# A change to a kernel

A Trainium2 kernel in Tile for eight cores. Each change is traced through the code before it is run; then its result is given, and at the end why.

## The inputs

From the reference program:

~~~python
kernel_name = 'mk_xattn_seq_d1_seqx_r4_669047'
~~~

The reference program's inputs, by name, type and shape, before any split over the cores:

~~~text
x: bfloat16 [32, 256, 320]
ctx_2048: bfloat16 [32, 120, 512]
fside_S_0: bfloat16 [256]
L0_xattn_W_q: bfloat16 [320, 320]
L0_xattn_W_k: bfloat16 [512, 320]
L0_xattn_W_v: bfloat16 [512, 320]
L0_xattn_W_k_ip: bfloat16 [512, 320]
L0_xattn_W_v_ip: bfloat16 [512, 320]
L0_xattn_W_out: bfloat16 [320, 320]
L0_xattn_b_out: bfloat16 [320]
~~~

## The kernel

This version passes the check below. Parts that the changes do not touch are left out, as marked.

~~~python
import numpy as np
import concourse.bass as bass
from concourse import mybir
from concourse.kernels.custom_comms.operand import get_peer_info
from concourse.libnrt import PhysicalAddress, logical_to_physical_core_id
AF = mybir.ActivationFunctionType
ALU = mybir.AluOpType
AX = mybir.AxisListType
BF = mybir.dt.bfloat16
F32 = mybir.dt.float32
NB, S, C, T, TX, E, H = 4, 256, 320, 120, 116, 512, 20
def input_shard_spec():
    c = ("core_a", "core_b", "hbm")
    return {"x": (c, None, None), "ctx_2048": (c, None, None)}
def _const_tables():
    p = np.arange(128)
    tab = np.zeros((128, 34), np.float32)
    for hl in range(8):
        tab[:, hl * 4 : 4 + hl * 4] = (p // 16 == hl)[:, None]
    tab[:, 32] = (p % 32) < 16
    tab[:, 33] = (p % 32) >= 16
    return tab
def kernel(tc, ins, outs):
# ... lines 24 to 29 left out
    tab_d = nc.inline_tensor(_const_tables(), name="tab")
    ET = mybir.EngineType
    LO, HI = float(2.0**-60), float(2.0**60)
    LAST = NB - 1
    with (
        tc.sbuf_pool(name="const", bufs=1) as cp,
        tc.sbuf_pool(name="pp", bufs=12) as ppool,
        tc.sbuf_pool(name="small", bufs=2) as sm,
        tc.psum_pool(name="psS", bufs=2) as psS,
        tc.psum_pool(name="psU", bufs=2) as psU,
        tc.psum_pool(name="psW", bufs=2) as psW,
    ):
        tab = cp.tile([128, 34], F32, name="tabs")
        hm = tab[:, 0:32]
        idn = cp.tile([128, 128], BF, name="idn")
        ones = cp.tile([128, 128], BF, name="ones")
        xs = cp.tile([128, 8, 384], BF, name="xs")
        ctxs = cp.tile([128, NB, E], BF, name="ctxs")
        Wq = cp.tile([128, 3, 384], BF, name="Wq")
        Wk = cp.tile([128, 4, 384], BF, name="Wk")
        Wv = cp.tile([128, 4, C], BF, name="Wv")
        Wki = cp.tile([128, 4, 384], BF, name="Wki")
        Wvi = cp.tile([128, 4, 384], BF, name="Wvi")
        Wo = cp.tile([128, 3, C], BF, name="Wo")
        Wpc = cp.tile([128, NB, C], BF, name="Wpc")
        bob = cp.tile([128, C], BF, name="bob")
        msk = cp.tile([128, 2], BF, name="msk")
        mh = cp.tile([128, 1], F32, name="mh")
        msk32 = cp.tile([128, 2], F32, name="msk32")
        xT = cp.tile([128, NB, 3, S], BF, name="xT")
        qT = cp.tile([128, NB, 3, S], BF, name="qT")
        ctxT = cp.tile([128, NB, 4, T], BF, name="ctxT")
        kE = cp.tile([128, NB, 3, TX], BF, name="kE")
        kO = cp.tile([128, NB, 3, TX], BF, name="kO")
        G = cp.tile([128, NB, T], BF, name="G")
        V = cp.tile([128, NB, H, 21], BF, name="V")
        rnip = cp.tile([128, 16], F32, name="rnip")
        ipx = cp.tile([16, E], BF, name="ipx")
        ipT = cp.tile([128, 4, 16], BF, name="ipT")
        kipb = cp.tile([128, 3, NB, 32], BF, name="kipb")
        vipb = cp.tile([128, 3, NB, 80], BF, name="vipb")
        aip = cp.tile([128, NB, 2, 80], F32, name="aip")
        comb = [cp.tile([128, 2, 512], BF, name=f"comb{i}") for i in range(2)]
        res = cp.tile([128, 8, C], BF, name="res")
        gath = cp.tile([128, NB, 7, 2 * C], BF, name="gath")
        rmx = cp.tile([128, 2, 2, H], F32, name="rmx")
        rmn = cp.tile([128, 2, 2, H], F32, name="rmn")
        good = cp.tile([128, 4 * H], BF, name="good")
        goodb = cp.tile([128, 4 * H], BF, name="goodb")
        flag = cp.tile([1, 1], F32, name="flag")
        flags = cp.tile([1, 8], F32, name="flags")
        fsum = cp.tile([1, 1], F32, name="fsum")
        fint = cp.tile([1, 1], mybir.dt.int32, name="fint")
        xsf = xs[:].rearrange("p q c -> p (q c)")[:, 0 : 8 * C]
        res2 = xsf.rearrange("p (q c) -> p q c", c=C)
        gath2 = cp.tile([128, 7, 8 * C], BF, name="gath2")
        def kview(w):
            return w[:, :].rearrange("(k p) c -> p k c", p=128)
        def load_x(b, eng):
            eng.dma_start(
                out=xs[:, 2 * b : 2 * b + 2, 0:C],
                in_=x[b].rearrange("(st p) c -> p st c", p=128),
            )
# ... lines 93 to 99 left out
        warm = cp.tile([128, 512], BF, name="warm")
# ... lines 101 to 139 left out
        for cb in comb:
# ... lines 141 to 144 left out
        def wtile(shape, dt, name):
            return psW.tile(shape, dt, name=name, tag="W")
        def utile(shape, dt, name):
            return psU.tile(shape, dt, name=name, tag="U")
        def prep_ctxT(b):
            ct = wtile([128, 4, 128], BF, "ct")
            for k in range(4):
                nc.tensor.transpose(
                    ct[:, k, 0:T], ctxs[0:T, b, k * 128 : (k + 1) * 128], idn[0:T, 0:T]
                )
            yield
            nc.scalar.copy(ctxT[:, b, :, :], ct[:, :, 0:T])
        def prep_xT(b):
            xt = wtile([128, 3, S], BF, "xt")
            for k in range(3):
                for st in range(2):
                    nc.tensor.transpose(
                        xt[:, k, st * 128 : (st + 1) * 128],
                        xs[:, 2 * b + st, k * 128 : (k + 1) * 128],
                        idn[:],
                    )
            yield
            nc.vector.tensor_copy(xT[:, b, :, :], xt[:])
        def prep_q(b, js, eng="act"):
            qp = wtile([128, 2, S], F32, "qp")
            for i, j in enumerate(js):
                for k in range(3):
                    nc.tensor.matmul(
                        qp[:, i, :],
                        lhsT=Wq[:, k, j * 128 : (j + 1) * 128],
                        rhs=xT[:, b, k, :],
                        start=k == 0,
                        stop=k == 2,
                    )
            yield
            dst = qT[:, b, js[0] : js[-1] + 1, :]
            if eng == "act":
                nc.scalar.mul(dst, qp[:, 0 : len(js), :], 0.25)
            else:
                nc.vector.tensor_scalar(dst, qp[:, 0 : len(js), :], 0.25, None, op0=ALU.mult)
        def prep_kG(b, js=(0, 1, 2), withG=True, split=False):
            kp = wtile([128, 4, 128], F32, "kp")
            n = len(js)
# ... lines 188 to 216 left out
        def prep_vc(b):
            nc.gpsimd.tensor_tensor(
                V[0:TX, b, :, 17:21],
                G[0:TX, b, TX:T].unsqueeze(1).to_broadcast([TX, H, 4]),
                rnip[0:TX, 4 * b : 4 * b + 4].unsqueeze(1).to_broadcast([TX, H, 4]),
                op=ALU.mult,
            )
            yield
        def prep_v(b):
            vp = wtile([128, 512], F32, "vp")
            for k in range(4):
                nc.tensor.matmul(
                    vp[0:TX, 0:C],
                    lhsT=ctxT[:, b, k, 0:TX],
                    rhs=Wv[:, k, :],
                    start=k == 0,
                    stop=k == 3,
                )
            yield
            nc.scalar.copy(
                V[0:TX, b, :, 0:16], vp[0:TX, 0:C].rearrange("p (h d) -> p h d", d=16)
            )
        def prep_rnip():
            junk = sm.tile([16, E], BF, name="junk", bufs=1)
            n2 = sm.tile([16, 1], F32, name="n2", bufs=1)
            nc.scalar.activation(junk[:], ipx[:], AF.Square, accum_out=n2[:])
            rn = sm.tile([16, 1], F32, name="rn", bufs=1)
            nc.vector.tensor_scalar(n2[:], n2[:], 1e-24, None, op0=ALU.max)
            nc.gpsimd.tensor_tensor(rn[:], n2[:], mh[0:16], op=ALU.pow)
            dg = sm.tile([16, 16], F32, name="dg", bufs=1)
# ... lines 247 to 249 left out
            on32 = sm.tile([16, 128], F32, name="on32", bufs=1)
# ... lines 251 to 256 left out
        def prep_ipT():
            it = wtile([128, 4, 16], BF, "it")
            for k in range(4):
                nc.tensor.transpose(
                    it[:, k, :], ipx[:, k * 128 : (k + 1) * 128], idn[0:16, 0:16]
                )
            yield
            nc.vector.tensor_copy(ipT[:], it[:])
        def prep_ip(which):
            W = (Wki, Wvi)[which]
# ... lines 267 to 277 left out
            for j in range(3):
# ... lines 279 to 295 left out
                )
        def prep_wa(b):
            wp = wtile([128, 512], F32, "wp")
            for j in range(3):
                kk = 128 if j < 2 else 64
                nc.tensor.matmul(
                    wp[0:80, 0:C],
                    lhsT=vipb[0:kk, j, b, :],
                    rhs=Wo[0:kk, j, :],
                    start=j == 0,
                    stop=j == 2,
                )
            for st in range(2):
                for j in range(3):
                    n = 32 if j < 2 else 16
                    o = C + st * 80 + j * 32
                    nc.tensor.matmul(
                        wp[:, o : o + n],
                        lhsT=qT[:, b, j, st * 128 : (st + 1) * 128],
                        rhs=kipb[:, j, b, 0:n],
                        start=True,
                        stop=True,
                    )
            yield
            nc.scalar.copy(Wpc[0:80, b, :], wp[0:80, 0:C])
            nc.scalar.copy(
                aip[:, b, :, :], wp[:, C : C + 160].rearrange("p (s f) -> p s f", s=2)
            )
        def heat(n, mk=None):
            hp = (mk or utile)([128, 512], F32, "hp")
            for _ in range(n):
                nc.tensor.matmul(
                    hp[:], lhsT=warm[:, 0:128], rhs=warm[:], start=True, stop=True
                )
        Pa, Wa, Pt, St, Sp = {}, {}, {}, {}, {}
# ... lines 331 to 345 left out
        def unit_S(b, u):
            sp = psS.tile([128, 2, 2, S], F32, name="sp", tag="S")
            if b < LAST or u == 2:
                uu = 4 if b == LAST else u
                for pr in range(2):
                    for i in range(2):
                        slot = 2 * uu + i
                        j, rg = slot // 4, 32 * (slot % 4)
                        nc.tensor.matmul(
                            sp[0:TX, i, pr, :],
                            lhsT=(kE, kO)[pr][rg : rg + 32, b, j, :],
                            rhs=qT[rg : rg + 32, b, j, :],
                            start=True,
                            stop=True,
                        )
            else:
                st, r0 = u // 3, 2 * ((u % 3) % 2)
                for jj in range(2):
                    for pr in range(2):
                        for i in range(2):
                            rg = 32 * (r0 + i)
                            nc.tensor.matmul(
                                sp[0:TX, i, jj, pr * 128 : pr * 128 + 128],
                                lhsT=(kE, kO)[pr][rg : rg + 32, b, jj, :],
                                rhs=qT[rg : rg + 32, b, jj, st * 128 : st * 128 + 128],
                                start=True,
                                stop=True,
                            )
            Sp[b, u] = sp
        def unit_exp(b, u):
            P = ppool.tile([128, 4, S], BF, name="P")
            po = P[0:TX]
            if b < LAST or u == 2:
                po = po.rearrange("p (i r) s -> p i r s", r=2)
            else:
                po = po.rearrange("p (i r) s -> p i r s", i=2)
            nc.scalar.activation(po, Sp[b, u][0:TX], AF.Exp)
            Pt[b, u] = P
            for h, st, ix in unit_heads(b, u):
                Pa[b, h, st] = P[(slice(0, TX),) + ix[1:]]
        def unit_U(b, u, heads=None):
            P = Pt[b, u]
            W = ppool.tile([128, 4, S], BF, name="W", bufs=10)
            for i in range(2):
                up = psU.tile([128, 2, S], F32, name="up", tag="U")
                nc.tensor.matmul(
                    up[0:TX],
                    lhsT=G[0:TX, b, 0:TX],
                    rhs=P[0:TX, 2 * i : 2 * i + 2, :],
                    start=True,
                    stop=True,
                )
                nc.vector.tensor_tensor(
                    W[0:TX, 2 * i : 2 * i + 2, :],
                    up[0:TX],
                    P[0:TX, 2 * i : 2 * i + 2, :],
                    op=ALU.mult,
                )
            for h, st, ix in heads or unit_heads(b, u):
                Wa[b, h, st] = W[(slice(0, TX),) + ix[1:]]
        def new_stats(b):
            for nm, sh in (("lu", [128, 2, 2, H]), ("rq", [128, 2, H]),
                           ("g", [128, 2, H, 4]), ("gm", [128, 2, H]), ("es", [128, 2, H])):
                St[b, nm] = sm.tile(sh, F32, name=nm)
        def pv_mm(b, pv, st, hs):
            for h in hs:
                nc.tensor.matmul(
                    pv[:, h * 22 : h * 22 + 21],
                    lhsT=Pa[b, h, st],
                    rhs=V[0:TX, b, h, :],
                    start=True,
                    stop=True,
                )
                nc.tensor.matmul(
                    pv[:, h * 22 + 21 : h * 22 + 22],
                    lhsT=Wa[b, h, st],
                    rhs=ones[0:TX, 0:1],
                    start=True,
                    stop=True,
                )
        def norms(b, pvv, ss, pool, later=False):
            lu, rq = St[b, "lu"], St[b, "rq"]
            rl, qm = lu[:, 0, ss, :], lu[:, 1, ss, :]
            rq = rq[:, ss, :]
            nc.vector.tensor_scalar(qm, pvv[:, :, :, 21], 1e-38, None, op0=ALU.max)
            if pool:
                nc.gpsimd.tensor_tensor(
                    rq, qm, mh[:].unsqueeze(2).to_broadcast([128, ss.stop - ss.start, H]), op=ALU.pow
                )
            else:
                nc.scalar.activation(rq, qm, AF.Ln)
                nc.scalar.activation(rq, rq, AF.Exp, scale=-0.5)
            nc.vector.reciprocal(rl, pvv[:, :, :, 16])
            def fin():
                nc.vector.scalar_tensor_tensor(
                    rq, in0=rl, scalar=1e12, in1=rq, op0=ALU.mult, op1=ALU.min
                )
            if later:
                return fin
            fin()
        def fin_pv(b, st):
            if st == 0:
                new_stats(b)
                St[b, "pvs"] = sm.tile([128, 2, 440], F32, name="pvs")
            pv = wtile([128, 512], F32, "pv")
            pv_mm(b, pv, st, range(H))
            yield
            nc.scalar.copy(St[b, "pvs"][:, st, :], pv[:, 0:440])
        def fin_st1(b, pool=False):
            norms(b, St[b, "pvs"][:].rearrange("p s (h e) -> p s h e", e=22), slice(0, 2), pool)
            check_acc(b)
            yield
        def fin_st2(b, eng):
            lu, rq, g = (St[b, nm] for nm in ("lu", "rq", "g"))
            pvv = St[b, "pvs"][:].rearrange("p s (h e) -> p s h e", e=22)
            eng.tensor_tensor(
                g[:], pvv[:, :, :, 17:21], rq[:].unsqueeze(3).to_broadcast([128, 2, H, 4]), op=ALU.mult
            )
            gf = g[:].rearrange("p s h n -> p s (h n)")
            eng.tensor_tensor(gf, gf, aip[:, b, :, :], op=ALU.add)
            for st in range(2):
                nc.gpsimd.tensor_tensor(
                    comb[b % 2][:, st, 0:C].rearrange("p (h d) -> p h d", d=16),
                    pvv[:, st, :, 0:16],
                    lu[:, 0, st, :].unsqueeze(2).to_broadcast([128, H, 16]),
                    op=ALU.mult,
                )
            yield
        def fin_ch1b(b, eng):
            g, gm = St[b, "g"], St[b, "gm"]
            nc.vector.tensor_reduce(gm[:], g[:], axis=AX.X, op=ALU.max)
            eng.tensor_tensor(
                g[:], g[:], gm[:].unsqueeze(3).to_broadcast([128, 2, H, 4]), op=ALU.subtract
            )
            yield
        def check_acc(b):
            lu = St[b, "lu"]
            nc.vector.tensor_tensor(rmx[:], rmx[:], lu[:], op=ALU.max)
            nc.vector.tensor_tensor(rmn[:], rmn[:], lu[:], op=ALU.min)
        def fin_ch1(b, eng, ss=slice(0, 2)):
            g, gm = St[b, "g"][:, ss], St[b, "gm"][:, ss]
            gf = g.rearrange("p s h n -> p s (h n)")
            eng.tensor_tensor(gf, gf, aip[:, b, ss, :], op=ALU.add)
            yield
            nc.vector.tensor_reduce(gm, g, axis=AX.X, op=ALU.max)
            eng.tensor_tensor(
                g, g, gm.unsqueeze(3).to_broadcast([128, ss.stop - ss.start, H, 4]), op=ALU.subtract
            )
        def fin_ch2(b, eng, ss=slice(0, 2), mid=None):
            n = ss.stop - ss.start
            g, es = St[b, "g"][:, ss], St[b, "es"][:, ss]
            nc.scalar.activation(g, g, AF.Exp)
            nc.vector.tensor_reduce(es, g, axis=AX.X, op=ALU.add)
            nc.vector.reciprocal(es, es)
            if mid:
                mid()
            if eng is nc.vector and n == 1:
                nc.vector.scalar_tensor_tensor(
                    comb[b % 2][:, ss, 384:464].rearrange("p s (h n) -> p s h n", n=4),
                    in0=es.unsqueeze(3).to_broadcast([128, n, H, 4]),
                    scalar=msk32[:, ss],
                    in1=g,
                    op0=ALU.mult,
                    op1=ALU.mult,
                )
                return
            eng.tensor_tensor(
                es, es, msk[:, ss].unsqueeze(2).to_broadcast([128, n, H]), op=ALU.mult
            )
            eng.tensor_tensor(
                comb[b % 2][:, ss, 384:464].rearrange("p s (h n) -> p s h n", n=4),
                g,
                es.unsqueeze(3).to_broadcast([128, n, H, 4]),
                op=ALU.mult,
            )
            yield
        def fin_tp(b, act=False):
            cb = comb[b % 2]
            tp = wtile([128, 2, 4, 128], BF, "tp")
            for st in range(2):
                for k in range(3):
                    nc.tensor.transpose(
                        tp[:, st, k, :], cb[:, st, k * 128 : (k + 1) * 128], idn[:]
                    )
                nc.tensor.transpose(tp[:, st, 3, :], cb[:, st, 384:512], idn[:])
            yield
            ts = sm.tile([128, 2, 4, 128], BF, name="ts")
            (nc.scalar.copy if act else nc.vector.tensor_copy)(ts[:], tp[:])
            St[b, "tsA"] = ts[:, :, 0:3, :]
            St[b, "tsB"] = ts[:, :, 3, :]
        def fin_tpA(b, sts=(0, 1), act=False, mk=None):
            cb = comb[b % 2]
            tp = (mk or wtile)([128, 2, 3, 128], BF, "tpA")
            for st in sts:
                for k in range(3):
                    nc.tensor.transpose(
                        tp[:, st, k, :], cb[:, st, k * 128 : (k + 1) * 128], idn[:]
                    )
            yield
            if (b, "tsA") not in St or len(sts) == 2:
                St[b, "tsA"] = sm.tile([128, 2, 3, 128], BF, name="tsA", bufs=1)
            ts = St[b, "tsA"]
            ss = slice(sts[0], sts[-1] + 1)
            (nc.scalar.copy if act else nc.vector.tensor_copy)(ts[:, ss], tp[:, ss])
        def fin_tpB(b, sts=(0, 1), act=False, mk=None):
            cb = comb[b % 2]
            tp = (mk or wtile)([128, 2, 128], BF, "tpB")
            for st in sts:
                nc.tensor.transpose(tp[0:81, st, :], cb[:, st, 384:465], idn[:])
            yield
            if (b, "tsB") not in St or len(sts) == 2:
                St[b, "tsB"] = sm.tile([128, 2, 128], BF, name="tsB", bufs=1)
            ts = St[b, "tsB"]
            ss = slice(sts[0], sts[-1] + 1)
            (nc.scalar.copy if act else nc.vector.tensor_copy)(ts[0:81, ss], tp[0:81, ss])
        def fp_res(b, st, fp):
            for k in range(3):
                n = min(128, C - k * 128)
                nc.tensor.matmul(
                    fp[:, k * 128 : k * 128 + n],
                    lhsT=xT[:, b, k, st * 128 : (st + 1) * 128],
                    rhs=idn[:, 0:n],
                    start=k == 0,
                    stop=False,
                )
        def fp_text(b, st, fp, first=False):
            for k in range(3):
                kk = 128 if k < 2 else 64
                nc.tensor.matmul(
                    fp[:, 0:C],
                    lhsT=St[b, "tsA"][0:kk, st, k, :],
                    rhs=Wo[0:kk, k, :],
                    start=first and k == 0,
                    stop=False,
                )
        def fp_ip(b, st, fp):
            nc.tensor.matmul(
                fp[:, 0:C],
                lhsT=St[b, "tsB"][0:81, st, :],
                rhs=Wpc[0:81, b, :],
                start=False,
                stop=True,
            )
        def fin_fp(b, st):
            fp = wtile([128, 512], F32, "fp")
            pool = b < LAST
            if not pool:
                fp_res(b, st, fp)
            fp_text(b, st, fp, pool)
            fp_ip(b, st, fp)
            yield
            if pool:
                fpc = sm.tile([128, C], F32, name="fpc", bufs=1)
                nc.scalar.copy(fpc[:], fp[:, 0:C])
                nc.gpsimd.tensor_tensor(
                    res[:, 2 * b + st, :], fpc[:], xs[:, 2 * b + st, 0:C], op=ALU.add
                )
            else:
                nc.scalar.copy(res[:, 2 * b + st, :], fp[:, 0:C])
        def fin_fpx(b, st):
            fp = wtile([128, 512], F32, "fp")
            fp_res(b, st, fp)
            fp_text(b, st, fp)
            fp_ip(b, st, fp)
            yield
            nc.scalar.copy(res2[:, 2 * b + st, :], fp[:, 0:C])
        groups = [list(range(8))]
        def phys_of(arm, r):
            lg = arm.logical - arm.logical % 8 + r
            ph = logical_to_physical_core_id(lg, arm.node_id_4, trn_type="TRN2")
            return PhysicalAddress.from_phys(ph, node_id=arm.node_id_4)
        def exchange(cc, sem, slots, mine, store):
            for arm in tc.SwitchCoreId([ET.Pool, ET.SP], n=128):
                rank = arm.logical % 8
                root = phys_of(arm, 0)
                if rank == 0:
                    total = 0
                    for r in range(1, 8):
                        src = phys_of(arm, r)
                        total += bin(get_peer_info(src, root).peer_dma_mask).count("1")
                    cc.wait_entry_barrier(synchronizes=[slots])
                    cc.wait_inc(sem, total, acquire=[slots])
                    store()
                else:
# ... lines 630 to 637 left out
                    )
        def send(cc, b, sts=(0, 1), sem=None):
            ss = slice(sts[0], sts[-1] + 1)
            cs = slice(sts[0] * C, (sts[-1] + 1) * C)
            mine = res[:, 2 * b + sts[0] : 2 * b + sts[-1] + 1, :]
            def store():
                ob = out.rearrange("(r b) (st p) c -> b p r st c", b=NB, p=128)[b]
                nc.sync.dma_start(out=ob[:, 0, ss], in_=mine)
                if len(sts) == 1:
                    nc.sync.dma_start(out=ob[:, 1:8, sts[0], :], in_=gath[:, b, :, cs])
                else:
                    for r in range(1, 8):
                        nc.sync.dma_start(
                            out=ob[:, r, ss],
                            in_=gath[:, b, r - 1, cs].rearrange("p (st c) -> p st c", c=C),
                        )
            exchange(
                cc,
                cc.sems[b] if sem is None else cc.sems[sem],
                gath[:, b, :, cs],
                mine.rearrange("p s c -> p (s c)"),
                store,
            )
            yield
        def check_send(cc):
            nc.vector.tensor_scalar(
                goodb[:], rmx[:].rearrange("p a s h -> p (a s h)"), HI, None, op0=ALU.is_le
            )
            nc.vector.scalar_tensor_tensor(
                good[:],
                in0=rmn[:].rearrange("p a s h -> p (a s h)"),
                scalar=LO,
                in1=goodb[:],
                op0=ALU.is_ge,
                op1=ALU.mult,
            )
            cq = wtile([128, 512], F32, "cq")
            nc.tensor.matmul(
                cq[0:1, 0 : 4 * H], lhsT=ones[:, 0:1], rhs=good[:], start=True, stop=True
            )
            nc.vector.tensor_reduce(flag[:], cq[0:1, 0 : 4 * H], axis=AX.X, op=ALU.add)
            cc.remote_dma_broadcast_einops(
                flags[:], flag[:], remote_sem=cc.sems[NB], repeat="R p f -> S p (R f)"
            )
        def check_recv(cc):
            cc.wait_inc(cc.sems[NB], 16, acquire=[flags[:]])
            nc.vector.tensor_reduce(fsum[:], flags[:], axis=AX.X, op=ALU.add)
            nc.vector.tensor_copy(fint[:], fsum[:])
        def run(t):
            for _ in t:
                pass
        def exact_P(b, u):
            P = ppool.tile([128, 4, S], BF, name="P")
            for st in range(2):
                sl = slice(st * 128, (st + 1) * 128)
                sp = psS.tile([128, 2, 512], F32, name="spx", tag="S")
                for i in range(2):
                    slot = 2 * u + i
                    j, rg = slot // 4, 32 * (slot % 4)
                    for pr in range(2):
                        nc.tensor.matmul(
                            sp[:, i, pr * TX : (pr + 1) * TX],
                            lhsT=qT[rg : rg + 32, b, j, sl],
                            rhs=(kE, kO)[pr][rg : rg + 32, b, j, :],
                            start=True,
                            stop=True,
                        )
                spv = sp[:, :, 0 : 2 * TX].rearrange("p i (r t) -> p i r t", t=TX)
                nm = sm.tile([128, 2, 2], F32, name="nm")
                nc.vector.tensor_reduce(nm[:], spv, axis=AX.X, op=ALU.max)
                nc.vector.tensor_scalar(nm[:], nm[:], -1.0, None, op0=ALU.mult)
                Px = sm.tile([128, 4, TX], BF, name="Px")
                for i in range(2):
                    for r in range(2):
                        nc.scalar.activation(
                            Px[:, 2 * i + r, :], spv[:, i, r, :], AF.Exp, bias=nm[:, i, r : r + 1]
                        )
                pt = wtile([128, 4, 128], BF, "pt")
                for h in range(4):
                    nc.tensor.transpose(pt[0:TX, h, :], Px[:, h, :], idn[:])
                nc.vector.tensor_copy(P[0:TX, :, sl], pt[0:TX])
            Pt[b, u] = P
            heads = [
                (4 * u + h, st, (slice(None), h, slice(st * 128, st * 128 + 128)))
                for h in range(4)
                for st in range(2)
            ]
            for h, st, ix in heads:
                Pa[b, h, st] = P[(slice(0, TX),) + ix[1:]]
            unit_U(b, u, heads)
        def exact_path(cc):
            for b in range(NB):
                for u in range(5):
                    exact_P(b, u)
                for t in (
                    fin_pv(b, 0),
                    fin_pv(b, 1),
                    fin_st1(b, True),
                    fin_st2(b, nc.gpsimd),
                    fin_ch1b(b, nc.gpsimd),
                    fin_ch2(b, nc.gpsimd),
                    fin_tpA(b),
                    fin_tpB(b),
                    fin_fpx(b, 0),
                    fin_fpx(b, 1),
                ):
                    run(t)
            def store():
                ob = out.rearrange("(r b) (st p) c -> p r (b st) c", b=NB, p=128)
                nc.sync.dma_start(out=ob[:, 0], in_=res2)
                for r in range(1, 8):
                    nc.sync.dma_start(
                        out=ob[:, r],
                        in_=gath2[:, r - 1, :].rearrange("p (q c) -> p q c", c=C),
                    )
            exchange(
                cc,
                cc.sems[NB + 1],
                gath2[:],
                xsf,
                store,
            )
        ev, held = {}, []
        def add(t, *slots):
            for n, ph in slots:
                ev.setdefault((n, ph), []).append(t)
        def warmup(n):
            while len(held) >= 2:
                run(held.pop(0))
            heat(n, wtile)
        hot = {}
        def phase(n, ph):
            for t in ev.get((n, ph), []):
                if ph == "C":
                    if n in hot:
                        warmup(hot[n])
                    while len(held) >= 2:
                        run(held.pop(0))
                    held.append(t)
                next(t, None)
                if ph != "C" and t in held and t.gi_frame is None:
                    held.remove(t)
        def pe(t, n, *more):
            add(t, (n, "C"), (n + 1, "A"), *more)
        add(prep_rnip(), (1, "B"), (3, "C"), (4, "A"))
        pe(prep_v(0), 1)
        pe(prep_ipT(), 1)
        add(prep_vc(0), (4, "B"))
        for b in range(1, NB):
            n0 = 5 * (b - 1)
            pe(prep_ctxT(b), max(n0 - 1, 0))
            pe(prep_xT(b), n0)
            pe(prep_kG(b), n0 + 1)
            pe(prep_q(b, (0, 1)), n0 + 2)
            if b == 1:
                pe(prep_ip(0), 2)
                pe(prep_ip(1), 3)
            add(prep_vc(b), (n0 + 6, "B"))
            pe(prep_v(b), n0 + 3)
            pe(prep_q(b, (2,)), n0 + 4)
            pe(prep_wa(b - 1), n0 + 4)
        pe(prep_wa(LAST), 5 * NB - 6)
        with tc.collective(
            replica_groups=groups, shared_outs=[gath[:], gath2[:], flags[:]], sems=NB + 3
        ) as cc:
            for b in range(LAST):
                n0 = 5 * (b + 1)
                fast = b == LAST - 1
                eng = nc.gpsimd
                pe(fin_pv(b, 0), n0)
                m = n0 + (0 if fast else 1)
                pe(fin_pv(b, 1), m)
                add(fin_st1(b), (m + 1, "B"))
                if fast:
                    add(fin_st2(b, nc.vector), (m + 2, "B"))
                    add(fin_ch1b(b, nc.vector), (m + 2, "B"))
                    add(fin_ch2(b, nc.gpsimd), (m + 3, "A"))
                    t = fin_tp(b, True)
                    add(t, (m + 3, "C"), (m + 4, "A"))
                    pe(fin_fp(b, 0), m + 4)
                else:
                    add(fin_st2(b, eng), (m + 2, "A"))
                    m += 3
                    add(fin_ch1b(b, eng), (m, "B"))
                    m += 1
                    add(fin_ch2(b, eng), (m, "B"))
                    m += 1
                    pe(fin_tp(b), m)
                    pe(fin_fp(b, 0), m + 1)
                    m += 1 if b == LAST - 2 else 2
                    pe(fin_fp(b, 1), m)
                    add(send(cc, b), (m + 1, "B"))
            with tc.manual_schedule(engines={ET.PE, ET.Activation, ET.DVE}):
                U = [(n // 5, n % 5) for n in range(5 * NB)]
                heat(7)
                run(prep_ctxT(0))
                run(prep_xT(0))
                heat(1)
                run(prep_kG(0, (0,), True, True))
                run(prep_q(0, (0,), "dve"))
                heat(1)
                unit_S(*U[0])
                unit_S(*U[1])
                unit_exp(*U[0])
                run(prep_kG(0, (1, 2), False))
                run(prep_q(0, (1, 2), "dve"))
                s0, s1 = slice(0, 1), slice(1, 2)
                def uh(u, st):
                    return [h for h, t, _ in unit_heads(LAST, u) if t == st]
                def vw(pv):
                    return pv[:, 0:440].rearrange("p (s h e) -> p s h e", s=1, e=22)
                def bc(t, n):
                    return t.unsqueeze(3).to_broadcast([128, 1, H, n])
                def cbv(ss):
                    return comb[LAST % 2][:, ss, 0:C].rearrange("p s (h d) -> p s h d", d=16)
                def ops(ss, pvv, ve, ge):
                    st = ss.start
                    sd = St[LAST, "lu"], St[LAST, "rq"][:, ss, :], St[LAST, "g"][:, ss]
                    lu, rq, g = sd
                    rl, qm = lu[:, 0, ss, :], lu[:, 1, ss, :]
                    gm, es = St[LAST, "gm"][:, ss], St[LAST, "es"][:, ss]
                    gf = g.rearrange("p s h n -> p s (h n)")
                    o = {}
                    o["qm"] = lambda: nc.vector.tensor_scalar(
                        qm, pvv[:, :, :, 21], 1e-38, None, op0=ALU.max
                    )
                    o["ln"] = lambda: nc.scalar.activation(rq, qm, AF.Ln)
                    o["rs"] = lambda: nc.scalar.activation(rq, rq, AF.Exp, scale=-0.5)
                    o["rl"] = lambda: nc.vector.reciprocal(rl, pvv[:, :, :, 16])
                    o["mn"] = lambda: nc.vector.scalar_tensor_tensor(
                        rq, in0=rl, scalar=1e12, in1=rq, op0=ALU.mult, op1=ALU.min
                    )
                    o["cv"] = lambda: ve.tensor_tensor(
                        cbv(ss), pvv[:, :, :, 0:16], bc(rl, 16), op=ALU.mult
                    )
                    o["g"] = lambda: ge.tensor_tensor(g, pvv[:, :, :, 17:21], bc(rq, 4), op=ALU.mult)
                    o["add"] = lambda: ge.tensor_tensor(gf, gf, aip[:, LAST, ss, :], op=ALU.add)
                    o["max"] = lambda: nc.vector.tensor_reduce(gm, g, axis=AX.X, op=ALU.max)
                    o["sub"] = lambda: nc.vector.tensor_tensor(g, g, bc(gm, 4), op=ALU.subtract)
                    o["exp"] = lambda: nc.scalar.activation(g, g, AF.Exp)
                    o["sum"] = lambda: nc.vector.tensor_reduce(es, g, axis=AX.X, op=ALU.add)
                    o["rec"] = lambda: nc.vector.reciprocal(es, es)
                    o["pip"] = lambda: nc.vector.scalar_tensor_tensor(
                        comb[LAST % 2][:, ss, 384:464].rearrange("p s (h n) -> p s h n", n=4),
                        in0=bc(es, 4),
                        scalar=msk32[:, st : st + 1],
                        in1=g,
                        op0=ALU.mult,
                        op1=ALU.mult,
                    )
                    def go(names):
                        for nm in names.split():
                            o[nm]()
                    return go
                pv30 = pv31 = None
                for n in range(5 * NB):
                    phase(n, "A")
                    if n == 5 * NB - 1:
                        pvs0 = sm.tile([128, 2, 440], F32, name="pvs")
                        nc.scalar.copy(pvs0[:, 0, :], pv30[:, 0:440])
                        d0 = ops(s0, vw(pvs0[:, 0, :]), nc.gpsimd, nc.gpsimd)
                        d0("qm ln rs rl mn g add cv")
                    else:
                        unit_exp(*U[n + 1])
                    unit_U(*U[n])
                    if n + 2 < 5 * NB:
                        unit_S(*U[n + 2])
                    phase(n, "B")
                    if n == 5 * NB - 2:
                        new_stats(LAST)
                        while len(held) >= 2:
                            run(held.pop(0))
                        pv30 = wtile([128, 512], F32, "pv30")
                        pv_mm(LAST, pv30, 0, range(H))
                    phase(n, "C")
                    if n == 5 * NB - 1:
                        pv31 = psS.tile([128, 2, 512], F32, name="pv31", tag="S")
                        for u in (2, 3):
                            pv_mm(LAST, pv31[:, 0, :], 1, uh(u, 1))
                fp31 = psS.tile([128, 2, 512], F32, name="fp31", tag="S")
                d1 = ops(s1, vw(pv31[:, 0, :]), nc.vector, nc.vector)
                d0("max sub exp")
                pv_mm(LAST, pv31[:, 0, :], 1, uh(4, 1))
                phase(5 * NB, "A")
                tA0 = fin_tpA(LAST, (0,), True, utile)
                next(tA0)
                fp30 = wtile([128, 512], F32, "fp30")
                fp_res(LAST, 0, fp30)
                fp_res(LAST, 1, fp31[:, 0, :])
                fp21 = fin_fp(LAST - 1, 1)
                next(fp21)
                d1("qm ln rs rl cv mn g")
                d0("sum")
                d1("add")
                d0("rec")
                d1("max")
                d0("pip")
                d1("sub")
                run(tA0)
                d1("exp")
                tA1 = fin_tpA(LAST, (1,), True, utile)
                next(tA1)
                run(tA1)
                run(fp21)
                run(send(cc, LAST - 1))
                tB0 = fin_tpB(LAST, (0,), True, utile)
                next(tB0)
                run(tB0)
                fp_text(LAST, 1, fp31[:, 0, :])
                fp_text(LAST, 0, fp30)
                fp_ip(LAST, 0, fp30)
                nc.scalar.copy(res[:, 2 * LAST, :], fp30[:, 0:C])
                run(send(cc, LAST, (0,)))
                d1("sum rec pip")
                check_acc(LAST)
                tB1 = fin_tpB(LAST, (1,), False, utile)
                next(tB1)
                run(tB1)
                fp_ip(LAST, 1, fp31[:, 0, :])
                nc.scalar.copy(res[:, 2 * LAST + 1, 0:160], fp31[:, 0, 0:160])
                nc.vector.tensor_copy(res[:, 2 * LAST + 1, 160:C], fp31[:, 0, 160:C])
                check_send(cc)
                run(send(cc, LAST, (1,), NB + 2))
            check_recv(cc)
            v = nc.values_load(fint[0:1, 0:1])
            with tc.If(v < 8 * 128 * 4 * H):
                exact_path(cc)
~~~

## The check

Each version is built for the chip and then run in the instruction-level simulator with its race detector on. The run must end, and the outputs must be finite and agree with the reference within bounds. A version can fail by a data race, a semaphore race, a deadlock, NaN or inf, wrong values, a read of memory that it has not written, or a refusal by the build. The simulator fills memory that was never written with NaN and refuses most reads of bytes that still belong to an earlier tile. Tile gives a tile its slot at its first write; tiles of one tag take their slots in the order in which the code first writes them, while other ready work may be reordered; a deadlock over slots is found when the kernel is built.

## Change 1, to the kernel above

~~~diff
--- before.py
+++ after.py
@@ -407,17 +407,18 @@
             for nm, sh in (("lu", [128, 2, 2, H]), ("rq", [128, 2, H]),
                            ("g", [128, 2, H, 4]), ("gm", [128, 2, H]), ("es", [128, 2, H])):
                 St[b, nm] = sm.tile(sh, F32, name=nm)
-        def pv_mm(b, pv, st, hs):
+        def pv_mm(b, pv, st, hs, off=0):
             for h in hs:
+                o = h * 22 + off
                 nc.tensor.matmul(
-                    pv[:, h * 22 : h * 22 + 21],
+                    pv[:, o : o + 21],
                     lhsT=Pa[b, h, st],
                     rhs=V[0:TX, b, h, :],
                     start=True,
                     stop=True,
                 )
                 nc.tensor.matmul(
-                    pv[:, h * 22 + 21 : h * 22 + 22],
+                    pv[:, o + 21 : o + 22],
                     lhsT=Wa[b, h, st],
                     rhs=ones[0:TX, 0:1],
                     start=True,
@@ -451,6 +452,20 @@
             pv_mm(b, pv, st, range(H))
             yield
             nc.scalar.copy(St[b, "pvs"][:, st, :], pv[:, 0:440])
+        def fin_pvc(b, h0, h1, sts=(0, 1)):
+            if h0 == 0:
+                new_stats(b)
+                St[b, "pvs"] = sm.tile([128, 2, 440], F32, name="pvs")
+            nh = h1 - h0
+            pv = wtile([128, 512], F32, "pv")
+            for i, st in enumerate(sts):
+                pv_mm(b, pv, st, range(h0, h1), (i * nh - h0) * 22)
+            yield
+            ss = slice(sts[0], sts[-1] + 1)
+            nc.scalar.copy(
+                St[b, "pvs"][:, ss, h0 * 22 : h1 * 22],
+                pv[:, 0 : len(sts) * nh * 22].rearrange("p (s f) -> p s f", s=len(sts)),
+            )
         def fin_st1(b, pool=False):
             norms(b, St[b, "pvs"][:].rearrange("p s (h e) -> p s h e", e=22), slice(0, 2), pool)
             check_acc(b)
@@ -533,6 +548,15 @@
             (nc.scalar.copy if act else nc.vector.tensor_copy)(ts[:], tp[:])
             St[b, "tsA"] = ts[:, :, 0:3, :]
             St[b, "tsB"] = ts[:, :, 3, :]
+        def fin_tph(b, st, act=False, mk=None):
+            cb = comb[b % 2]
+            tp = (mk or wtile)([128, 4, 128], BF, "tph")
+            for k in range(4):
+                nc.tensor.transpose(tp[:, k, :], cb[:, st, k * 128 : (k + 1) * 128], idn[:])
+            yield
+            ts = sm.tile([128, 4, 128], BF, name="tsh")
+            (nc.scalar.copy if act else nc.vector.tensor_copy)(ts[:], tp[:])
+            St[b, "ts", st] = ts
         def fin_tpA(b, sts=(0, 1), act=False, mk=None):
             cb = comb[b % 2]
             tp = (mk or wtile)([128, 2, 3, 128], BF, "tpA")
@@ -573,7 +597,11 @@
                 kk = 128 if k < 2 else 64
                 nc.tensor.matmul(
                     fp[:, 0:C],
-                    lhsT=St[b, "tsA"][0:kk, st, k, :],
+                    lhsT=(
+                        St[b, "ts", st][0:kk, k, :]
+                        if (b, "ts", st) in St
+                        else St[b, "tsA"][0:kk, st, k, :]
+                    ),
                     rhs=Wo[0:kk, k, :],
                     start=first and k == 0,
                     stop=False,
@@ -581,14 +609,18 @@
         def fp_ip(b, st, fp):
             nc.tensor.matmul(
                 fp[:, 0:C],
-                lhsT=St[b, "tsB"][0:81, st, :],
+                lhsT=(
+                    St[b, "ts", st][0:81, 3, :]
+                    if (b, "ts", st) in St
+                    else St[b, "tsB"][0:81, st, :]
+                ),
                 rhs=Wpc[0:81, b, :],
                 start=False,
                 stop=True,
             )
         def fin_fp(b, st):
             fp = wtile([128, 512], F32, "fp")
-            pool = b < LAST
+            pool = b < LAST - 1
             if not pool:
                 fp_res(b, st, fp)
             fp_text(b, st, fp, pool)
@@ -659,7 +691,7 @@
                 store,
             )
             yield
-        def check_send(cc):
+        def check_mm():
             nc.vector.tensor_scalar(
                 goodb[:], rmx[:].rearrange("p a s h -> p (a s h)"), HI, None, op0=ALU.is_le
             )
@@ -675,6 +707,9 @@
             nc.tensor.matmul(
                 cq[0:1, 0 : 4 * H], lhsT=ones[:, 0:1], rhs=good[:], start=True, stop=True
             )
+            St["cq"] = cq
+        def check_send(cc):
+            cq = St["cq"]
             nc.vector.tensor_reduce(flag[:], cq[0:1, 0 : 4 * H], axis=AX.X, op=ALU.add)
             cc.remote_dma_broadcast_einops(
                 flags[:], flag[:], remote_sem=cc.sems[NB], repeat="R p f -> S p (R f)"
@@ -726,6 +761,9 @@
                 Pa[b, h, st] = P[(slice(0, TX),) + ix[1:]]
             unit_U(b, u, heads)
         def exact_path(cc):
+            for b in (LAST - 1, LAST):
+                for st in range(2):
+                    St.pop((b, "ts", st), None)
             for b in range(NB):
                 for u in range(5):
                     exact_P(b, u)
@@ -795,38 +833,38 @@
             add(prep_vc(b), (n0 + 6, "B"))
             pe(prep_v(b), n0 + 3)
             pe(prep_q(b, (2,)), n0 + 4)
-            pe(prep_wa(b - 1), n0 + 4)
-        pe(prep_wa(LAST), 5 * NB - 6)
+        for b, n in enumerate((7, 12, 15, 16)):
+            pe(prep_wa(b), n)
         with tc.collective(
             replica_groups=groups, shared_outs=[gath[:], gath2[:], flags[:]], sems=NB + 3
         ) as cc:
-            for b in range(LAST):
-                n0 = 5 * (b + 1)
+            pe(fin_pvc(LAST, 0, 16, (0,)), 17)
+            pe(fin_pvc(LAST, 16, 20, (0,)), 18)
+            for b, (p0, p1, q1, q2, q3, q4, q5, tp, f0, f1) in enumerate(
+                (
+                    (5, 6, (7, "B"), (8, "A"), (9, "B"), (9, "B"), (10, "B"), 11, 14, 15),
+                    (8, 10, (11, "B"), (12, "A"), (13, "B"), (13, "B"), (14, "B"), 16, 17, 17),
+                    (13, 15, (16, "B"), (17, "B"), (17, "B"), (18, "A"), None, 18, 19, 19),
+                )
+            ):
                 fast = b == LAST - 1
-                eng = nc.gpsimd
-                pe(fin_pv(b, 0), n0)
-                m = n0 + (0 if fast else 1)
-                pe(fin_pv(b, 1), m)
-                add(fin_st1(b), (m + 1, "B"))
+                eng = nc.vector if fast else nc.gpsimd
+                pe(fin_pvc(b, 0, 10), p0)
+                pe(fin_pvc(b, 10, 20), p1)
+                add(fin_st1(b), q1)
+                add(fin_st2(b, eng), q2)
+                add(fin_ch1b(b, eng), q3)
+                add(fin_ch2(b, nc.gpsimd), q4 if fast else q5)
                 if fast:
-                    add(fin_st2(b, nc.vector), (m + 2, "B"))
-                    add(fin_ch1b(b, nc.vector), (m + 2, "B"))
-                    add(fin_ch2(b, nc.gpsimd), (m + 3, "A"))
-                    t = fin_tp(b, True)
-                    add(t, (m + 3, "C"), (m + 4, "A"))
-                    pe(fin_fp(b, 0), m + 4)
+                    pe(fin_tph(b, 0, True), tp)
+                    pe(fin_tph(b, 1), tp)
+                    pe(fin_fp(b, 0), f0)
+                    pe(fin_fp(b, 1), f1)
                 else:
-                    add(fin_st2(b, eng), (m + 2, "A"))
-                    m += 3
-                    add(fin_ch1b(b, eng), (m, "B"))
-                    m += 1
-                    add(fin_ch2(b, eng), (m, "B"))
-                    m += 1
-                    pe(fin_tp(b), m)
-                    pe(fin_fp(b, 0), m + 1)
-                    m += 1 if b == LAST - 2 else 2
-                    pe(fin_fp(b, 1), m)
-                    add(send(cc, b), (m + 1, "B"))
+                    pe(fin_tp(b), tp)
+                    pe(fin_fp(b, 0), f0)
+                    pe(fin_fp(b, 1), f1)
+                    add(send(cc, b), (f1 + 1, "B"))
             with tc.manual_schedule(engines={ET.PE, ET.Activation, ET.DVE}):
                 U = [(n // 5, n % 5) for n in range(5 * NB)]
                 heat(7)
@@ -889,13 +927,11 @@
                         for nm in names.split():
                             o[nm]()
                     return go
-                pv30 = pv31 = None
+                pv31 = None
                 for n in range(5 * NB):
                     phase(n, "A")
                     if n == 5 * NB - 1:
-                        pvs0 = sm.tile([128, 2, 440], F32, name="pvs")
-                        nc.scalar.copy(pvs0[:, 0, :], pv30[:, 0:440])
-                        d0 = ops(s0, vw(pvs0[:, 0, :]), nc.gpsimd, nc.gpsimd)
+                        d0 = ops(s0, vw(St[LAST, "pvs"][:, 0, :]), nc.gpsimd, nc.gpsimd)
                         d0("qm ln rs rl mn g add cv")
                     else:
                         unit_exp(*U[n + 1])
@@ -903,59 +939,42 @@
                     if n + 2 < 5 * NB:
                         unit_S(*U[n + 2])
                     phase(n, "B")
-                    if n == 5 * NB - 2:
-                        new_stats(LAST)
-                        while len(held) >= 2:
-                            run(held.pop(0))
-                        pv30 = wtile([128, 512], F32, "pv30")
-                        pv_mm(LAST, pv30, 0, range(H))
                     phase(n, "C")
                     if n == 5 * NB - 1:
                         pv31 = psS.tile([128, 2, 512], F32, name="pv31", tag="S")
                         for u in (2, 3):
                             pv_mm(LAST, pv31[:, 0, :], 1, uh(u, 1))
-                fp31 = psS.tile([128, 2, 512], F32, name="fp31", tag="S")
                 d1 = ops(s1, vw(pv31[:, 0, :]), nc.vector, nc.vector)
                 d0("max sub exp")
+                phase(5 * NB, "A")
+                run(send(cc, LAST - 1))
                 pv_mm(LAST, pv31[:, 0, :], 1, uh(4, 1))
-                phase(5 * NB, "A")
-                tA0 = fin_tpA(LAST, (0,), True, utile)
-                next(tA0)
+                fp31 = psS.tile([128, 2, 512], F32, name="fp31", tag="S")
                 fp30 = wtile([128, 512], F32, "fp30")
+                fp_res(LAST, 1, fp31[:, 0, :])
                 fp_res(LAST, 0, fp30)
-                fp_res(LAST, 1, fp31[:, 0, :])
-                fp21 = fin_fp(LAST - 1, 1)
-                next(fp21)
-                d1("qm ln rs rl cv mn g")
-                d0("sum")
-                d1("add")
-                d0("rec")
-                d1("max")
-                d0("pip")
-                d1("sub")
-                run(tA0)
-                d1("exp")
+                d0("sum rec pip")
+                t0 = fin_tph(LAST, 0, True, utile)
+                next(t0)
+                d1("qm ln rs rl cv mn g add")
+                run(t0)
+                fp_text(LAST, 0, fp30)
+                fp_ip(LAST, 0, fp30)
+                d1("max sub exp")
                 tA1 = fin_tpA(LAST, (1,), True, utile)
                 next(tA1)
                 run(tA1)
-                run(fp21)
-                run(send(cc, LAST - 1))
-                tB0 = fin_tpB(LAST, (0,), True, utile)
-                next(tB0)
-                run(tB0)
-                fp_text(LAST, 1, fp31[:, 0, :])
-                fp_text(LAST, 0, fp30)
-                fp_ip(LAST, 0, fp30)
                 nc.scalar.copy(res[:, 2 * LAST, :], fp30[:, 0:C])
                 run(send(cc, LAST, (0,)))
+                fp_text(LAST, 1, fp31[:, 0, :])
+                check_acc(LAST)
                 d1("sum rec pip")
-                check_acc(LAST)
                 tB1 = fin_tpB(LAST, (1,), False, utile)
                 next(tB1)
                 run(tB1)
+                check_mm()
                 fp_ip(LAST, 1, fp31[:, 0, :])
-                nc.scalar.copy(res[:, 2 * LAST + 1, 0:160], fp31[:, 0, 0:160])
-                nc.vector.tensor_copy(res[:, 2 * LAST + 1, 160:C], fp31[:, 0, 160:C])
+                nc.scalar.copy(res[:, 2 * LAST + 1, :], fp31[:, 0, 0:C])
                 check_send(cc)
                 run(send(cc, LAST, (1,), NB + 2))
             check_recv(cc)
~~~

### Trace

1. The hunks in order.
- `pv_mm` gains `off`, a column shift inside one W bank.
- `fin_pvc` is new: a W tile `pv`, a partial write of `St[b,"pvs"]`, and the call to `new_stats`.
- `fin_tph` is new: a W or U tile `tph`, the sm tag `tsh`, and the key `(b,"ts",st)`.
- `fp_text` and `fp_ip` choose between `ts` and `tsA`/`tsB`.
- `fin_fp` sets `pool = b < LAST - 1`.
- `check_send` is split, with `St["cq"]` carrying the PSUM tile.
- `exact_path` pops the `ts` keys.
- `prep_wa` moves to n = 7, 12, 15, 16, writing `Wpc` and `aip`.
- The per-batch schedule becomes a table.
- The tail loses `pv30` and `pvs0`, and its operations are reordered.

2. Do the `off` columns stay in the bank? For `fin_pvc(b,10,20)`, i=0 gives off = -220, so h=10 lands at 0 and h=19 at 198..219. For i=1, off = (10-10)*22 = 0, so h=10 lands at 220 and h=19 ends at 440. `fin_pvc(LAST,0,16,(0,))` ends at 352, and (16,20) has off = -352 and ends at 88. All are below 512 fp32, one 2 KiB bank, and each matmul has its own columns with start and stop. The copies move 2x220, 1x352 and 1x88 elements, matching their destination widths.

3. Are the heads ready? For b<LAST, unit u uses slots 2u and 2u+1, two heads each, so heads 4u..4u+3. b=0: heads 0..9 need u=2 (n=2) and are used at 5. b=1: u=2 is n=7, used at 8; u=4 is n=9, used at 10. b=2: u=2 is n=12, used at 13; u=4 is n=14, used at 15. For LAST, u=0 and u=1 (n=15, 16) belong to st 0 and u=2 (n=17) to slots 8 and 9. The calls at 17 and 18 come after `unit_U` of the same n. `unit_heads` is left out, but these indices follow from the printed `unit_S`.

4. Is V ready for LAST? `prep_v(3)` is at n0+3 = 13, copied at (14,"A"). `prep_vc(3)` is at (16,"B"). Both precede (17,"C").

5. Do the W slots jam? In phase C, `while len(held) >= 2: run(held.pop(0))` finishes the oldest generator before another starts, so at most two W tiles wait for their copies. At n=19 the C items are the two `fin_fp(2,·)`, and `phase(5 * NB, "A")` finishes them before `fp30`. Later `cq` takes the other W slot. The S tag has `pv31` and then `fp31`; the slot of U[19]'s `sp` is free after `unit_exp` at n=18. No cycle appears.

6. Do the sm tags rotate safely? `new_stats` runs at n = 5, 8, 13, 17. The call at 13 reuses b=0's slots, last used by `fin_ch2(0)` at (10,"B"). The call at 17 reuses b=1's, last used at (14,"B"). The third `tsh` is the tail's `t0`; it reuses the slot read by `fin_fp(2,0)` at n=19, already traced.

7. Now `aip`. `prep_wa(b)` is the visible writer: `nc.scalar.copy(aip[:, b, :, :], ...)` after its yield. With `enumerate((7, 12, 15, 16))` the writes come at (8,"A"), (13,"A"), (16,"A"), (17,"A"), or sooner inside the same C phase if popped, but never before that C phase. The reader is `fin_st2`: `eng.tensor_tensor(gf, gf, aip[:, b, :, :], op=ALU.add)`, before its yield.
- b=0: the read is at (8,"A"). `prep_wa(0)` was added to that list earlier than `fin_st2(0)`, so write then read.
- b=2: the read is at (17,"B"), the write at (16,"A"). In order.
- LAST: the read is in `d0` at n=19, the write at (17,"A"). In order.
- b=1: the read is at q2 = `(12, "A")`. `prep_wa(1)` does not begin until `phase(12, "C")`. The read precedes the write.

8. Could something rescue b=1? Could the generator be started early? Only `phase` and `run` advance it, and it enters `held` only at (12,"C"). Could Tile move the write first? Tile orders accesses by dependency as traced, so a read traced first makes the later copy wait for it. Before the change `prep_wa(1)` sat at n0+4 = 9 with the copy at 10, and `fin_st2(1)` at (13,"A"); the move of both ends crossed them. Could an earlier fill exist? Lines 101 to 139 are left out and unseen; no printed line other than `prep_wa` writes `aip`. `aip` is a bufs=1 constant tile, and its b=1 part is 160 fp32 per partition.

9. What follows the read? The bytes are still the NaN fill. If the read is let through, the add on GpSimd puts NaN in `g` for b=1; `fin_ch1b` takes max and subtracts, `fin_ch2` exponentiates and sums, and NaN enters `comb[1][:, :, 384:464]`. `fin_tp(1)` transposes it and `fp_ip` multiplies it into `res` rows of b=1. `check_acc` looks at `lu` only, so the exact-path flag does not see it. The operands are legal SBUF tensors of equal shape, so nothing here refuses the build.

10. Remaining places. `fin_fp(2)` uses `fp_res` through `xT` with start at k=0, then `fp_text` with first False: one group in one bank. `send(1)` at (18,"B") follows both copies at (18,"A"). `exact_path` pops `ts`, so `fin_fpx` reads fresh `tsA` and `tsB`. `comb[1]` is rewritten at n=19, after `fin_tp(1)` at 16. `exchange` is partly left out; its printed arguments keep their shapes.

11. Weighing. The certain fault is the add of `aip[:, 1]` at n=12 before its first printed write. No build-time cycle or illegal operand was found ahead of it. An unseen memset would turn it into wrong values. The origin is an unwritten read; if it is let through, the stated behaviour of the simulator is a NaN fill, and the expected symptom is NaN on the way to batch 1's output; a report as an unwritten read is the close alternative.

Verdict before the run: it produces NaN or inf (chance of passing: 4 in 100).

### Result

The version was refused by the build.

~~~text
ValueError: Not enough space for pool "small" with 22.4375 kb per partition, max_allocated=0 in MemoryType.SB. There was 21.5625 kb per partition left
Pool allocated at kernel.py:47
~~~

## Trying a fix

Pool `small` needs 22.4375 KiB (22976 bytes) per partition and 21.5625 KiB (22080) is left, an excess of 896 bytes. The change's new tag `tsh`, 1024 bytes times `bufs=2`, adds 2048 bytes; without it the printed tags sum to 20928. A repair must save 896 bytes without starving a live tile. One `tsh` buffer would hold back the copy of the second batch-2 half until the first half's last read at n=19. `ts` can halve: batch 0's last read is at (15,"C"), and batch 1's tile is first written at (17,"A"), saving 2048 bytes. Step 7's separate ordering fault also stands: `aip[:, 1]` is read at (12,"A"), while `prep_wa(1)` starts at (12,"C"). Starting it at 11 puts its copy before `fin_st2(1)`. The other three batches are already in order.

~~~diff
--- before.py
+++ after.py
@@ -545,5 +545,5 @@
                 nc.tensor.transpose(tp[:, st, 3, :], cb[:, st, 384:512], idn[:])
             yield
-            ts = sm.tile([128, 2, 4, 128], BF, name="ts")
+            ts = sm.tile([128, 2, 4, 128], BF, name="ts", bufs=1)
             (nc.scalar.copy if act else nc.vector.tensor_copy)(ts[:], tp[:])
             St[b, "tsA"] = ts[:, :, 0:3, :]
@@ -834,5 +834,5 @@
             pe(prep_v(b), n0 + 3)
             pe(prep_q(b, (2,)), n0 + 4)
-        for b, n in enumerate((7, 12, 15, 16)):
+        for b, n in enumerate((7, 11, 15, 16)):
             pe(prep_wa(b), n)
         with tc.collective(
~~~

The pool falls to 20.4375 KiB, below the 21.5625 available. The single `ts` slot is free by n=15, before its second write. At n=11 three W generators now start, but `held` finishes the oldest before the third, and the inputs of `prep_wa(1)` are long ready. The residual risk is a fault in left-out lines or in the reordered tail that the space refusal hid; the printed lifetimes make a pass likely. Chance of passing: 82 in 100.

The patched version passed the check.

The run confirms that the smaller pool fits and that no further fault shows in the simulator; the patched version was not run on a chip. One `ts` buffer cures the shortage, giving up only a second `ts` in flight, which this schedule does not use. `Px` at one buffer would also free enough, 928 bytes. The `prep_wa(1)` hunk had no run of its own, so its need rests on the printed order.

## Why change 1 failed

Without `offset=`, a pool is reserved whole: every tag, padded and multiplied by its buffers, must fit in what the earlier pools leave, whether or not the tiles are live together. That rule is what the message applies. Before the change `sm` fitted with 1152 bytes to spare; no old tag disappears, since `pvs`, `ts`, `tsA` and `tsB` stay in use.

The second fault has its own rule: a read traced before a write gets no dependency on it. Before the change `prep_wa(1)` at n=9 stood ahead of `fin_st2(1)` at (13,"A").

On a chip. The build refuses this version, so no program exists and nothing reaches a chip.

The trace in hindsight. No step added up SBUF. Step 1 listed "the sm tag `tsh`", step 6 asked only whether its slots rotate safely, and step 9 concluded that "nothing here refuses the build" from operand shapes alone. The printed `const` tiles come to 145696 bytes and `pp` to 12 × 2048 + 10 × 2048 = 45056. Against the roughly 208 KiB usable that the Trainium skill's page "SBUF — State Buffer" gives, about 22240 bytes remain, too few for `sm`.

The `aip` finding of steps 7 to 9 follows from the printed order, but the build stopped first and its effect was never run. The patched version does not have the inverted order. Step 11 ranked that fault first without having ruled out an earlier refusal.

To carry over. When a change adds a tile name to a pool in a kernel that nearly fills SBUF, multiply the new tag by its buffers and sum all pools in bytes before tracing run-time faults; here 2 KiB was too much.
